# A change to a kernel

A Trainium2 kernel in raw Bass for eight cores. Each change is traced through the code before it is run; then its result is given, and at the end why.

## The inputs

From the reference program:

~~~python
kernel_name = 'mk_macaron_d1_jaxref_1024_1448ea'
def setup_inputs(seed: int = 0):
    np.random.seed(seed)
    _w = jnp.asarray
    def _L0_attn_setup():
        import jax, jax.numpy as jnp
        import numpy as np
        DIM = 1024
        DIM_HEAD = 128
        HEADS = 8
        DIM_INNER = DIM_HEAD * HEADS
        key = jax.random.key(seed)
        k_x, k_qkv, k_out = jax.random.split(key, 3)
        x = jax.random.normal(k_x, (2, 2048, DIM), dtype=jnp.float32)
        gamma = jnp.ones((DIM,), dtype=jnp.float32)
        w_qkv = jax.random.uniform(k_qkv, (DIM_INNER * 3, DIM), dtype=jnp.float32, minval=-1.0, maxval=1.0) / np.sqrt(DIM)
        w_out = jax.random.uniform(k_out, (DIM, DIM_INNER), dtype=jnp.float32, minval=-1.0, maxval=1.0) / np.sqrt(DIM_INNER)
        return {'x': x, 'gamma': gamma, 'w_qkv': w_qkv, 'w_out': w_out}
    _L0_attn_in = _L0_attn_setup()
    def _L0_ffn_setup():
        import jax, jax.numpy as jnp
        import numpy as np
        LORA_DIM = 16
        LORA_TOKEN_INDEX = 1
        B, S, D, H = (4, 2048, 1024, 4096)
        key = jax.random.key(seed)
        ks = jax.random.split(key, 6)
        x = jax.random.normal(ks[0], (B, S, D), dtype=jnp.float32)
        W1 = jax.random.normal(ks[1], (H, D), dtype=jnp.float32) * 0.02
        b1 = jnp.zeros((H,), dtype=jnp.float32)
        W2 = jax.random.normal(ks[2], (D, H), dtype=jnp.float32) * 0.02
        b2 = jnp.zeros((D,), dtype=jnp.float32)
        scale = jnp.asarray(0.001, dtype=jnp.float32)
        return {'x': x, 'W1': W1, 'b1': b1, 'W2': W2, 'b2': b2, 'scale': scale}
    _L0_ffn_in = _L0_ffn_setup()
    _d = {
        "L0_attn_x": _L0_attn_in["x"],
        "L0_attn_gamma": _L0_attn_in["gamma"],
        "L0_attn_w_qkv": _L0_attn_in["w_qkv"],
        "L0_attn_w_out": _L0_attn_in["w_out"],
        "L0_ffn_W1": _L0_ffn_in["W1"],
        "L0_ffn_b1": _L0_ffn_in["b1"],
        "L0_ffn_W2": _L0_ffn_in["W2"],
        "L0_ffn_b2": _L0_ffn_in["b2"],
        "L0_ffn_scale": _L0_ffn_in["scale"],
    }
    _x0 = _d["L0_attn_x"]
    _d["L0_attn_x"] = jax.random.normal(jax.random.fold_in(jax.random.key(seed), 1), (16, 2048, 1024), dtype=_x0.dtype)
    del _x0
    return _d
~~~

## The kernel

This version passes the check below. Parts that the changes do not touch are left out, as marked.

~~~python
import contextlib
import numpy as np
import ml_dtypes
import concourse.bass as bass
import concourse.mybir as mybir
F32 = mybir.dt.float32
BF16 = mybir.dt.bfloat16
AF = mybir.ActivationFunctionType
ALU = mybir.AluOpType
AX = mybir.AxisListType
bfnp = ml_dtypes.bfloat16
DM = 1024
S = 2048
BPC = 2
H = 4096
CC = 8
HC = 32
# ... lines 18 to 24 left out
LN_EPS = 1e-5
QO0, K0, V0 = 0, 5 * S, 8 * S
NSLAB = 24
SLABW = 4096
SM_B1, SM_GAM, SM_B2, SM_SCALE, SM_W = 0, HC, HC + CC, HC + 2 * CC, HC + 2 * CC + 1
# ... lines 30 to 48 stand in the diff
        self.sem, self.step, self.known = sem, step, known
        self.seen, self.n = {}, 0
    def up(self, key):
        self.n += self.step
        self.seen[key] = self.n
        return self.step
    def at(self, key):
        return self.known[key] if self.known is not None else 1
COMPUTE_SIGS = (
# ... lines 58 to 64 stand in the diff
def fresh(st, seq, ti):
    return ti == 0 and not (st == "f1" and seq > 0)
def quads(st, seq, ti):
# ... lines 68 to 77 stand in the diff
    return st == "f1" and seq == 0 and n0 < NT
def applied_by_pool(st, seq, n0, cc):
    return cold(st, seq, n0) and 4 <= cc < 7
# ... lines 81 to 88 left out
def weight_uses():
    out = []
    for seq in range(BPC):
        for st in ("f1", "at", "f2"):
# ... lines 93 to 96 left out
            for ti in range(2):
                for q in range(8):
                    out.append((("w1", st, seq, ti, q), q))
                for oc in range(8):
                    out.append((("w2", st, seq, ti, oc), 8 + oc))
    return out
USES = weight_uses()
USE_NO = {name: n for n, (name, _) in enumerate(USES)}
FEED = [n for n, (name, _) in enumerate(USES) if name[0] != "at"]
# ... lines 106 to 112 stand in the diff
FIRST += [("q", 0, 3), ("k", 0, 3)] + [("v", 0, t) for t in range(12, 16)]
LATER = [("q", 1, 3), ("k", 1, 3)]
LATER += [(kind, h, nb) for kind, h in (("q", 2), ("k", 2), ("q", 3), ("k", 3), ("q", 4), ("k", 4)) for nb in range(4)]
LATER += [("v", 1, t) for t in range(16)]
PART0 = [("p0", qb, oc) for qb in (2, 3) for oc in range(CC)]
for _h in range(5, HEADS):
    LATER += [(kind, _h, nb) for kind in "qk" for nb in range(4)]
# ... lines 120 to 128 stand in the diff
    def __init__(self):
        self.items, self.now, self.due, self.open, self.norm_at = [], 0.0, [], False, 0.0
    def settle(self):
        later, held = [], False
        for t, item in sorted(self.due, key=lambda d: d[0]):
            if t <= self.now and not (self.open and item[0] in ("norm", "bound")) and not (held and item[0] == "sq"):
                self.items.append(item)
            else:
                held = held or item[0] == "norm"
# ... lines 138 to 177 left out
    for ui, (h, qb) in enumerate(UNITS):
# ... lines 179 to 220 left out
def emit(tables):
    nc = bass.Bass("TRN2", target_bir_lowering=False)
    C = host_constants()
# ... lines 224 to 226 left out
    smallh = nc.dram_tensor("smallh", [128, SM_W], F32, kind="ExternalInput").ap()
    evd = nc.dram_tensor("evd", [2, 2, 16, DM], BF16, kind="Internal").ap()
    consts = {k: nc.inline_tensor(v, name=k).ap() for k, v in C.items()}
    with contextlib.ExitStack() as ctx:
        def sb(name, shape, dtype):
            return ctx.enter_context(nc.sbuf_tensor(name, shape, dtype))
# ... lines 233 to 242 left out
        ev = [sb(f"ev{i}", [128, 512], BF16) for i in range(2)]
# ... lines 244 to 246 left out
        small = sb("small", [128, SM_W], F32)
        b2half = sb("b2half", [128, CC], F32)
        ident = sb("ident", [128, 128], BF16)
        meanb = sb("meanb", [128, 128], BF16)
        onesb = sb("onesb", [128, 128], BF16)
        meanf = sb("meanf", [128, 128], F32)
        partb = sb("partb", [128, 128], BF16)
        tri = sb("tri", [128, 128], BF16)
        cols = sb("cols", [128, 6], F32)
        nrm = sb("nrm", [128, 2], F32)
        nrd = sb("nrd", [128, 8], F32)
        nrx = sb("nrx", [128, 4], F32)
# ... lines 259 to 265 left out
        evt = [pb[:, 1024 * i: 1024 * (i + 1)].bitcast(F32) for i in range(4)]
        ps = [ctx.enter_context(nc.psum_tensor(f"ps{i}", [128, 512], F32)) for i in range(8)]
        p7b = ps[7][:, :].bitcast(BF16)
        g = {}
        for name in COMPUTE_SIGS:
            g[name] = Sig(ctx.enter_context(nc.semaphore(name=name)), 1, tables.get(name))
        for name in DMA_SIGS:
            g[name] = Sig(ctx.enter_context(nc.semaphore(name=name)), 16, tables.get(name))
        def rsl(cc, t0, w=512):
            return R[:, cc * S + t0: cc * S + t0 + w]
        def xsl(st, cc, n0, w=512):
            slot = (n0 // 512) if st == "at" else (n0 // 512) % 2
            c0 = slot * 4096 + cc * 512 + n0 % 512
# ... lines 279 to 281 left out
        def r_ready(e, st, seq, n0, cc):
# ... lines 283 to 290 left out
            else:
                qb = n0 // 512
                if qb < 2:
# ... lines 294 to 299 stand in the diff
        def evicter(kind, h):
            return "proj_evd" if h >= (1 if kind == "v" else 2) else "proj_ev"
# ... lines 302 to 311 left out
        def four_squares(st, seq, n0):
            return n0 < NT and st != "at" and fresh(st, seq, 0)
        def sq_place(st, seq, n0, cc):
            if four_squares(st, seq, n0):
                return xn[:, 4096 + (cc % 4) * 512: 4608 + (cc % 4) * 512]
            return sqt[:, (cc % 2) * 512:(cc % 2 + 1) * 512]
# ... lines 318 to 324 stand in the diff
            return oddc[(2 * seq + (st == "f2")) % 2]
        def released(n):
            name = USES[n][0]
            if name[0] == "w1":
# ... lines 329 to 343 left out
        def tensor_program(pe):
            freed = {}
            def bank_free(b):
                if b in freed:
                    name, key = freed[b]
                    pe.wait_ge(g[name].sem, g[name].at(key))
            def ln_mean(st, seq, n0):
                k = (st, seq, n0)
                src, _, _, b, _ = ln_places(st, n0)
                bank_free(b)
                if pool_sum(st, seq, n0):
                    pe.wait_ge(g["addp"].sem, g["addp"].at((k, 6)))
                else:
                    pe.wait_ge(g["add"].sem, g["add"].at((k, 6)))
                pe.matmul(ps[b][:, :], meanf[:, :], src[:, :], start=True, stop=True).then_inc(
                    g["sum_mm"].sem, g["sum_mm"].up(k))
                freed[b] = ("sub", (k, CC - 1))
            def ln_square(st, seq, n0, cc):
                k = (st, seq, n0)
                b = ln_places(st, n0)[4]
                if cc == 0:
                    bank_free(b)
                pe.wait_ge(g["sq"].sem, g["sq"].at((k, cc)))
                pe.matmul(ps[b][:, :], meanb[:, :], sq_place(st, seq, n0, cc), start=(cc == 0), stop=(cc == CC - 1)).then_inc(g["sq_mm"].sem, g["sq_mm"].up((k, cc)))
                freed[b] = ("var", k)
            def turn_tokens(st, seq):
                pe.wait_ge(g["tok"].sem, g["tok"].at((st, seq)))
                bank_free(7)
                for cc in range(CC):
                    i = pe.transpose(p7b[0:16, cc * 128:(cc + 1) * 128], tk[:, cc * 16:(cc + 1) * 16], ident[:, :])
                i.then_inc(g["tr_mm"].sem, g["tr_mm"].up((st, seq)))
                freed[7] = ("lq_ev", (st, seq))
# ... lines 376 to 384 stand in the diff
                    return
                a, b = norms
# ... lines 387 to 405 left out
            def ffn(st, seq):
                f = (st, seq)
                for ti in range(2):
                    t0 = ti * NT
                    base = USE_NO[("w1", st, seq, ti, 0)]
                    for n, (q, nh) in enumerate(quads(st, seq, ti)):
# ... lines 412 to 418 stand in the diff
                            for i in range(4):
                                if c0 == 0:
                                    bank_free(i)
                                for cc in range(c0, c1):
                                    if i == 0 and cc % 4 == 0:
                                        pe.wait_ge(g["wbt"].sem, g["wbt"].at((use, cc // 4)))
# ... lines 425 to 429 left out
                                if c1 == CC:
                                    m.then_inc(g["h_mm"].sem, g["h_mm"].up((f, ti, q, nh, i)))
# ... lines 432 to 437 left out
                    for n in range(16):
                        oc, nh = n // 2, n % 2
# ... lines 440 to 443 left out
                        pe.wait_ge(g["gelu"].sem, g["gelu"].at((f, ti, 7, nh, 3)))
                        for k in range(HC):
                            if k % 16 == 0:
                                pe.wait_ge(g["wbt"].sem, g["wbt"].at((use, k // 16)))
                            m = pe.matmul(ps[b][:, :], wt[:, k * 128:(k + 1) * 128], h_act(k // 4 + 8 * (k % 4), nh),
                                          start=(k == 0), stop=(k == HC - 1))
                            if k % 8 == 7:
                                if k == HC - 1:
                                    m.then_inc(g["w2_mm"].sem, g["w2_mm"].up((f, ti, oc, nh)))
                                w2_side(st, seq, ti, n, k // 8)
                        freed[b] = ("w2_ev", (f, ti, oc, nh))
            def start():
# ... lines 456 to 461 stand in the diff
            def attn(seq):
                wo = {}
                def out_projection(qb, oc, b, f0, f1, first, last):
# ... lines 465 to 473 left out
                    if last and f1 == HPH:
                        m.then_inc(g["op_mm"].sem, g["op_mm"].up((seq, "p0", qb, oc)))
                        freed[b] = ("resa", (seq, "p0", qb, oc))
                    elif last:
                        m.then_inc(g["op_mm"].sem, g["op_mm"].up((seq, qb, oc)))
                        freed[b] = ("ope" if tail_on_pool(qb, oc) else "resa", (seq, qb, oc))
                pe.wait_ge(g["late"].sem, g["late"].at("all"))
                turn, scoring, groups = 0, False, 0
                for item in SCHED:
# ... lines 483 to 486 left out
                    if what == "proj":
# ... lines 488 to 497 left out
                        for cc in range(4 * half, 4 * half + 4):
# ... lines 499 to 501 left out
                            else:
                                c0 = cc * 512 + (h % 4) * 128
# ... lines 504 to 553 left out
                    elif what == "pv":
                        _, h, qb, kt, gi, ui = item
                        w0 = 128 * max(0, kt - 4 * qb)
                        ob, p0 = 3 + ui % 2, (gi % 8) * 512
# ... lines 558 to 566 left out
                    elif what == "sum":
# ... lines 568 to 570 left out
                        for j in range(4):
                            kt = 4 * batch + j
                            w0 = 128 * max(0, kt - 4 * qb)
                            p0 = ((gi - 3 + j) % 8) * 512
# ... lines 575 to 577 left out
                            else:
                                m = pe.matmul(ps[5][32 * j:32 * j + 32, w0:512], onesb[:, 0:32],
                                              pb[:, p0 + w0:p0 + 512], start=(batch == 0), stop=(batch == qb))
                        m.then_inc(g["rs_mm"].sem, g["rs_mm"].up((seq, ui, batch)))
# ... lines 582 to 605 stand in the diff
                ffn("f1", seq)
                attn(seq)
                ffn("f2", seq)
        def scalar_program(act):
            held = {}
# ... lines 611 to 613 left out
            def ln_square(st, seq, n0, cc):
                k = (st, seq, n0)
                r_ready(act, st, seq, n0, cc)
                slot = f"xq{cc % 4}" if four_squares(st, seq, n0) else f"sqt{cc % 2}"
                free(slot)
                act.activation(sq_place(st, seq, n0, cc), rsl(cc, n0), AF.Square).then_inc(g["sq"].sem, g["sq"].up((k, cc)))
                held[slot] = [("sq_mm", (k, cc))]
            def ln_musq(st, seq, n0):
                k = (st, seq, n0)
                _, mus, _, b, _ = ln_places(st, n0)
                if mus is tA:
                    free("tA")
                act.wait_ge(g["sum_mm"].sem, g["sum_mm"].at(k))
                act.activation(mus[:, :], ps[b][:, :], AF.Square).then_inc(g["musq"].sem, g["musq"].up(k))
            def ln_rstd(st, seq, n0):
# ... lines 629 to 633 left out
                act.activation(dev[:, :], mus[:, :], AF.Ln, bias=cols[:, 1:2] if st == "at" else cols[:, 0:1]).then_inc(
# ... lines 635 to 639 left out
            def ln_squares(st, seq, n0, cc0=0, cc1=CC):
                for cc in range(cc0, cc1):
                    ln_square(st, seq, n0, cc)
            def tokens(st, seq):
                lt = lt_place(st, seq)
# ... lines 645 to 648 left out
                act.copy(lt, p7b[0:16, :]).then_inc(g["lt_ev"].sem, g["lt_ev"].up((st, seq)))
                free(f"odd{(2 * seq + (st == 'f2')) % 2}")
                odd = tk[:, :].rearrange("p (c t) -> p c t", c=CC)[:, :, 1:16:2].rearrange("p c i -> p i c")
                act.mul(odd_at(st, seq)[:, :].rearrange("p (i c) -> p i c", c=CC), odd, scol).then_inc(
# ... lines 653 to 655 left out
                act.dma_start(evd[par][0], lt).then_inc(g["evw"].sem, g["evw"].up((st, seq)))
                if not fresh(st, seq, 0):
                    act.wait_ge(g["evw"].sem, g["evw"].at((st, seq)))
                act.copy(sqt[0:16, :].rearrange("t (b s o) -> t b s o", b=2, s=4),
                         p7b[0:16, :].rearrange("t (b o s) -> t b s o", b=2, s=4)).then_inc(
                    g["lq_ev"].sem, g["lq_ev"].up((st, seq)))
                act.wait_ge(g["lq_ev"].sem, g["lq_ev"].at((st, seq)))
# ... lines 663 to 684 stand in the diff
                mean_copy(st, seq, 512)
                ln_rstd(st, seq, 512)
            def mean_copy(st, seq, n0):
                act.copy(evt[n0 // 512][:, :], ps[ln_places(st, n0)[3]][:, :]).then_inc(
                    g["mcopy"].sem, g["mcopy"].up((st, seq, n0)))
            def ffn(st, seq):
                f = (st, seq)
                for ti in range(2):
                    for n, (q, nh) in enumerate(quads(st, seq, ti)):
                        for i in range(4):
                            hc = 4 * q + i
                            act.wait_ge(g["h_mm"].sem, g["h_mm"].at((f, ti, q, nh, i)))
                            act.activation(h_act(hc, nh), ps[i][:, :], AF.Gelu, bias=b1c[:, hc:hc + 1]).then_inc(
                                g["gelu"].sem, g["gelu"].up((f, ti, q, nh, i)))
                    norms = next_norms(st, seq, ti)
                    for n in range(16):
                        oc, nh = n // 2, n % 2
                        act.wait_ge(g["w2_mm"].sem, g["w2_mm"].at((f, ti, oc, nh)))
                        if n == 0 and st == "f2" and ti == 0:
                            act.wait_ge(g["resp"].sem, g["resp"].at((seq, 3, CC - 1)))
                        if n >= 2:
                            act.wait_ge(g["res"].sem, g["res"].at((seq, st, oc - 1, ti * NT + nh * 512)))
                        act.activation(evt[n % 2][:, :], ps[n % 4][:, :], AF.Identity, scale=0.5,
                                       bias=b2half[:, oc:oc + 1]).then_inc(
                            g["w2_ev"].sem, g["w2_ev"].up((f, ti, oc, nh)))
# ... lines 710 to 735 left out
            def attn(seq):
                act.wait_ge(g["res"].sem, g["res"].at((seq, "f1", CC - 1, S - 512)))
                turn, scoring, groups = 0, False, 0
                for item in SCHED:
# ... lines 740 to 744 left out
                    if what == "proj" and item[4] == 1:
# ... lines 746 to 759 left out
                        if groups == 2:
                            ln_musq("at", seq, 1536)
                        if groups == 5:
                            ln_rstd("at", seq, 1536)
                        groups += 1
# ... lines 765 to 770 stand in the diff
                            act.wait_ge(g["rs_mm"].sem, g["rs_mm"].at((seq, ui, qb)))
                        else:
                            act.wait_ge(g["comb"].sem, g["comb"].at((seq, ui)))
                        act.activation(rec[:, :], ps[5][:, :], AF.Ln).then_inc(g["take"].sem, g["take"].up((seq, ui)))
# ... lines 775 to 777 left out
                    elif what == "root":
                        h = item[1]
                        act.wait_ge(g["nprod"].sem, g["nprod"].at((seq, h, 1)))
                        act.activation(nrx[:, 3:4], nrx[:, 2:3], AF.Ln, scale=float(DM * DM), bias=cols[:, 1:2]).then_inc(
                            g["nln"].sem, g["nln"].up((seq, h)))
                        act.wait_ge(g["nln"].sem, g["nln"].at((seq, h)))
                        act.activation(nrx[:, 3:4], nrx[:, 3:4], AF.Exp, scale=0.5).then_inc(
                            g["nsqrt"].sem, g["nsqrt"].up((seq, h)))
                    elif what == "s":
                        _, h, qb, kt, gi, ui = item
                        w0 = 128 * max(0, kt - 4 * qb)
                        p0 = (gi % 8) * 512
# ... lines 790 to 794 left out
                        act.activation(pb[:, p0 + w0:p0 + 512], ps[S_BANK[gi % 3]][:, w0:512], AF.Exp,
                                       bias=negm[:, h:h + 1]).then_inc(g["exp"].sem, g["exp"].up((seq, gi)))
# ... lines 797 to 821 stand in the diff
                    front("f1", 0)
                ffn("f1", seq)
                attn(seq)
                ffn("f2", seq)
        def vector_program(dve):
            held = {}
# ... lines 828 to 830 left out
            def ln_add(st, seq, n0, j):
                k = (st, seq, n0)
                t = ln_places(st, n0)[0]
                if j == 0 and st != "at":
                    r_ready(dve, st, seq, n0, 0)
                if j == 0 or st == "at" or cold(st, seq, n0):
                    r_ready(dve, st, seq, n0, j + 1)
                if j == 0:
                    if t is tB:
                        free("tB")
                        held["tB"] = [("sum_mm", k)]
                    else:
                        free("tC")
                    i = dve.tensor_add(t[:, :], rsl(0, n0), rsl(1, n0))
                else:
                    dve.wait_ge(g["add"].sem, g["add"].at((k, j - 1)))
                    i = dve.tensor_add(t[:, :], t[:, :], rsl(j + 1, n0))
                i.then_inc(g["add"].sem, g["add"].up((k, j)))
# ... lines 849 to 851 left out
            def ln_var(st, seq, n0):
# ... lines 853 to 856 left out
                dve.tensor_sub(mus[:, :], ps[b][:, :], mus[:, :]).then_inc(g["var"].sem, g["var"].up(k))
            def ln_one(st, seq, n0, cc):
                k = (st, seq, n0)
                _, _, dev, b, _ = ln_places(st, n0)
                if cc == 0:
                    dve.wait_ge(g["rstd"].sem, g["rstd"].at(k))
                    free("tB")
                    free("xn")
                t = tB if cc % 2 == 0 else tA
                mine = [c for c in range(cc) if c % 2 == cc % 2 and not applied_by_pool(st, seq, n0, c)]
                if mine:
                    dve.wait_ge(g["xnd"].sem, g["xnd"].at((st, seq, n0, mine[-1])))
                dve.tensor_sub(t[:, :], rsl(cc, n0), ps[b][:, :]).then_inc(g["sub"].sem, g["sub"].up((k, cc)))
                dve.wait_ge(g["sub"].sem, g["sub"].at((k, cc)))
                if st == "at":
                    i = dve.scalar_tensor_tensor(xsl(st, cc, n0), t[:, :], gamc[:, cc:cc + 1], dev[:, :], ALU.mult,
                                                 ALU.mult)
                else:
                    i = dve.tensor_mul(xsl(st, cc, n0), t[:, :], dev[:, :])
                i.then_inc(g["xnd"].sem, g["xnd"].up((st, seq, n0, cc)))
                held["tB"] = [("xnd", (st, seq, n0, CC - 1))]
                if dev is tC:
                    held["tC"] = [("xnd", (st, seq, n0, CC - 1))]
# ... lines 880 to 896 left out
            def make(n, half):
                kind, st, seq, ti, j = USES[n][0]
                if half == 0:
                    if even_on_pe(n):
                        dve.wait_ge(g["even_mm"].sem, g["even_mm"].at(n))
                    else:
                        dve.wait_ge(g[f"ev{n % 2}"].sem, g[f"ev{n % 2}"].at(n))
                    dve.wait_ge(g["odd"].sem, g["odd"].at((st, seq)))
                    if n >= 3:
                        name, key = released(n - 3)
                        dve.wait_ge(g[name].sem, g[name].at(key))
                dve.wait_ge(g[f"fl{half}"].sem, g[f"fl{half}"].at(n))
                odd = odd_at(st, seq)
                i0 = j // 2 + (4 if kind == "w2" else 0)
                for k in range(4):
                    cc = half * 4 + k
                    i = dve.scalar_tensor_tensor(wb[n % 3][:, cc * 512:(cc + 1) * 512], even_place(n)[:, :],
                                                 odd[:, i0 * 8 + cc: i0 * 8 + cc + 1],
                                                 F[half][:, k * 512:(k + 1) * 512], ALU.mult, ALU.add)
                i.then_inc(g["wbt"].sem, g["wbt"].up((n, half)))
            def make_slab(n):
                make(n, 0)
                make(n, 1)
            def w2_side(st, seq, ti, n):
# ... lines 921 to 947 left out
                if ahead < len(USES) and USES[ahead][0][0] != "at":
                    make(ahead, n % 2)
            def ffn(st, seq):
                f = (st, seq)
                for ti in range(2):
# ... lines 953 to 958 stand in the diff
                        else:
                            make(base + 1, 0)
                            ln_one(st, seq, 512, 0)
                            make(base + 1, 1)
                        ln_apply(st, seq, 512, 1 if cold(st, seq, 512) else 0)
# ... lines 964 to 967 left out
                    for n in range(16):
                        oc, nh = n // 2, n % 2
                        n0 = t0 + nh * 512
                        dve.wait_ge(g["w2_ev"].sem, g["w2_ev"].at((f, ti, oc, nh)))
                        dve.tensor_add(rsl(oc, n0), rsl(oc, n0), evt[n % 2][:, :]).then_inc(
                            g["res"].sem, g["res"].up((seq, st, oc, n0)))
                        w2_side(st, seq, ti, n)
            def start():
# ... lines 976 to 982 left out
                ln_one("f1", 0, 0, 3)
                make(0, 1)
                ln_var("f1", 0, 512)
                ln_one("f1", 0, 0, 7)
# ... lines 987 to 992 stand in the diff
                    ln_one("at", seq, 1024, cc)
                    if cc == 2:
# ... lines 995 to 1000 stand in the diff
                    if what == "s" and not scoring:
                        scoring, turn = True, 0
                    if what in ("op", "p0", "norm", "bound"):
                        rot = (6, 7) if scoring else (0, 1, 2)
                        b = rot[turn % len(rot)]
                    if what == "proj" and item[4] == 1:
# ... lines 1007 to 1009 left out
                        if evicter(kind, h) == "proj_evd":
# ... lines 1011 to 1018 left out
                            else:
                                c0 = kcol(h, nb * 512) if kind == "k" else vcol(h, nb)
# ... lines 1021 to 1028 left out
                    elif what == "sq":
# ... lines 1030 to 1034 left out
                        c0 = qcol(h, nb) if kind == "q" else kcol(h, nb * 512)
                        dve.tensor_mul(nsq[nb], arena[:, c0:c0 + 512], arena[:, c0:c0 + 512]).then_inc(
                            g["nsq"].sem, g["nsq"].up((seq, kind, h, nb)))
                    elif what == "norm":
# ... lines 1039 to 1045 left out
                        if kind == "q" and held.get("nrd"):
                            dve.wait_ge(g["bnd_mm"].sem, g["bnd_mm"].at(held["nrd"]))
                        dve.tensor_scalar_mul(nrd[:, 4 * w:4 * w + 4], cols[:, 2:6], nrm[:, w:w + 1]).then_inc(
                            g["nmask"].sem, g["nmask"].up((seq, kind, h)))
                        held["nrd"] = (seq, h)
                    elif what == "bound":
# ... lines 1052 to 1054 left out
                        dve.reduce_max(nrx[:, 0:2], ps[b][:, 0:8].rearrange("p (w j) -> p w j", j=4), AX.X).then_inc(
                            g["nprod"].sem, g["nprod"].up((seq, h, 0)))
                        dve.wait_ge(g["nprod"].sem, g["nprod"].at((seq, h, 0)))
                        dve.tensor_mul(nrx[:, 2:3], nrx[:, 0:1], nrx[:, 1:2]).then_inc(
# ... lines 1059 to 1066 left out
                    elif what == "split":
                        _, h, qb, ui = item
                        dve.wait_ge(g["rs_mm"].sem, g["rs_mm"].at((seq, ui, qb)))
                        dve.tensor_copy(hi, ps[5][:, :]).then_inc(g["hi"].sem, g["hi"].up((seq, ui)))
                        dve.wait_ge(g["hi"].sem, g["hi"].at((seq, ui)))
                        dve.tensor_sub(lo, ps[5][:, :], hi).then_inc(g["lo"].sem, g["lo"].up((seq, ui)))
                    elif what == "out":
# ... lines 1074 to 1078 left out
                        dve.tensor_mul(arena[:, o0:o0 + 512], ps[3 + ui % 2][:, :], rec[:, :]).then_inc(
                            g["oaev"].sem, g["oaev"].up((seq, ui)))
# ... lines 1081 to 1097 stand in the diff
                ffn("f1", seq)
                attn(seq)
                ffn("f2", seq)
        def gpsimd_program(pool):
            held = {}
            def attn_load(n):
                sig, key = released(n - 3)
                pool.wait_ge(g[sig].sem, g[sig].at(key))
                ld = g[f"wc{n % 3}"]
                pool.dma_start(wb[n % 3][:, :], wall[USES[n][1]], max_dma_last_dim=4096).then_inc(ld.sem, ld.up(n))
            def ln_add(st, seq, n0, j):
                k = (st, seq, n0)
                t = ln_places(st, n0)[0]
                if cold(st, seq, n0) and j == 0:
                    r_ready(pool, st, seq, n0, 0)
                r_ready(pool, st, seq, n0, j + 1)
                if j == 0:
                    if st == "f2":
                        pool.wait_ge(g["nrm_mm"].sem, g["nrm_mm"].at((seq, "k", HEADS - 1)))
                    i = pool.tensor_add(t[:, :], rsl(0, n0), rsl(1, n0))
                else:
                    pool.wait_ge(g["addp"].sem, g["addp"].at((k, j - 1)))
                    i = pool.tensor_add(t[:, :], t[:, :], rsl(j + 1, n0))
                i.then_inc(g["addp"].sem, g["addp"].up((k, j)))
            def ln_apply(st, seq, n0):
                dev = ln_places(st, n0)[2]
                pool.wait_ge(g["mcopy"].sem, g["mcopy"].at((st, seq, n0)))
                pool.wait_ge(g["rstd"].sem, g["rstd"].at((st, seq, n0)))
                if n0 > 0:
                    pool.wait_ge(g["even_mm"].sem, g["even_mm"].at(1))
                    pool.wait_ge(g["evw"].sem, g["evw"].at((st, seq)))
                for cc in range(CC):
                    if applied_by_pool(st, seq, n0, cc):
                        t = evt[2]
                        if held.get("t"):
                            pool.wait_ge(g["xnp"].sem, g["xnp"].at(held["t"]))
                        pool.tensor_sub(t[:, :], rsl(cc, n0), evt[n0 // 512][:, :]).then_inc(
                            g["subp"].sem, g["subp"].up((st, seq, n0, cc)))
                        pool.wait_ge(g["subp"].sem, g["subp"].at((st, seq, n0, cc)))
                        pool.tensor_mul(xsl(st, cc, n0), t[:, :], dev[:, :]).then_inc(
# ... lines 1138 to 1143 stand in the diff
                ln_apply("f1", 0, 512)
            def attn(seq):
                first = USE_NO[("at", seq, 0, 2)]
                slab_of = {("at", seq, hh, m): n for n, (name, _) in enumerate(USES) for hh in range(2) for m in range(4)
# ... lines 1148 to 1150 left out
                pool.wait_ge(g["late"].sem, g["late"].at("all"))
                for item in SCHED:
# ... lines 1153 to 1159 left out
                    elif what == "s" and item[3] >= 4 * item[2]:
                        _, h, qb, kt, gi, ui = item
                        c0 = (gi % 8) * 512 + 128 * (kt - 4 * qb)
                        pool.wait_ge(g["exp"].sem, g["exp"].at((seq, gi)))
                        pool.tensor_mul(pb[:, c0:c0 + 128], pb[:, c0:c0 + 128], tri[:, :]).then_inc(
                            g["mask"].sem, g["mask"].up((seq, gi)))
# ... lines 1166 to 1178 stand in the diff
                for ti in range(2):
                    if seq + 1 == BPC and ti == 1:
                        continue
                    for oc in range(CC):
                        pool.wait_ge(g["res"].sem, g["res"].at((seq, "f2", oc, ti * NT + 512)))
# ... lines 1184 to 1195 left out
        def sync_program(sp):
# ... lines 1197 to 1203 left out
            def even_load(k, n):
                kind, st, seq, ti, j = USES[n][0]
                par, t, q = (2 * seq + (st == "f2")) % 2, 2 * (j // 2), 0
                sig = g["evw"]
                if kind == "w2":
                    t, q, sig = t + 8, 1, g["evq"]
                sp.wait_ge(sig.sem, sig.at((st, seq)))
                before = [m for m in FEED[:k] if m % 2 == n % 2 and not even_on_pe(m)]
                if before:
                    sp.wait_ge(g["wbt"].sem, g["wbt"].at((before[-1], 1)))
                ld = g[f"ev{n % 2}"]
                sp.dma_start(ev[n % 2][:, :],
                             evd[par][q][t:t + 1, (j % 2) * 512:(j % 2 + 1) * 512].broadcast_to([128, 512])).then_inc(
                    ld.sem, ld.up(n))
            x_block(0)
            for k, n in enumerate(FEED):
# ... lines 1220 to 1244 stand in the diff
                    n0 = NT + nh * 512
                    sp.wait_ge(g["res"].sem, g["res"].at((BPC - 1, "f2", oc, n0)))
                    sp.dma_start(outT[BPC - 1][oc][:, n0:n0 + 512], rsl(oc, n0)).then_inc(last.sem, last.up((oc, nh)))
            sp.wait_ge(last.sem, last.n)
# ... lines 1249 to 1285 left out
    for core in range(x.shape[0] // BPC):
# ... lines 1287 to 1295 left out
    return np.ascontiguousarray(np.concatenate(outs, axis=0))
# ... lines 1297 to 1302 left out
~~~

## The check

Each version is built for the chip and then run in the instruction-level simulator with its race detector on. The run must end, and the outputs must be finite and agree with the reference within bounds. A version can fail by a data race, a semaphore race, a deadlock, NaN or inf, wrong values, a read of memory that it has not written, or a refusal by the build. The simulator fills memory that was never written with NaN and refuses most reads of bytes that still belong to an earlier tile.

## Change 1, to the kernel above

~~~diff
--- before.py
+++ after.py
@@ -30,19 +30,13 @@
 def host_constants():
     c = {}
     c["ident_bf"] = np.eye(128, dtype=bfnp)
-    c["mean_bf"] = np.full((128, 128), 1.0 / DM, bfnp)
-    c["ones_bf"] = np.ones((128, 128), bfnp)
-    c["part_bf"] = np.full((128, 128), 1.0 / 32, bfnp)
-    c["mean_f32"] = np.full((128, 128), 1.0 / DM, np.float32)
     j = np.arange(128)[None, :]
     k = np.arange(128)[:, None]
     c["tri_bf"] = np.where(j >= k, 1.0, 0.0).astype(bfnp)
-    cols = np.zeros((128, 6), np.float32)
-    cols[:, 0] = LN_EPS
-    cols[:, 1] = 1e-30
+    mask = np.zeros((128, 4), np.float32)
     for i in range(4):
-        cols[32 * i, 2 + i] = 1.0
-    c["cols_f32"] = cols
+        mask[32 * i, i] = 1.0
+    c["mask_f32"] = mask
     return c
 class Sig:
     def __init__(self, sem, step, known):
@@ -58,7 +52,7 @@
     "sum_mm", "sq_mm", "tr_mm", "even_mm", "h_mm", "w2_mm", "proj_mm", "nrm_mm", "s_mm", "rs_mm", "pv_mm", "op_mm",
     "sq", "musq", "lnv", "rstd", "lt_ev", "odd", "gelu", "w2_ev", "proj_ev", "proj_evd", "nsq", "bnd_mm", "nmask", "nln", "nsqrt", "exp", "b2h",
     "add", "var", "sub", "xnd", "res", "nmax", "nprod", "nneg", "recip", "hi", "lo", "comb", "take", "oaev", "mask", "tsub", "tok", "lq_ev", "addp", "ope", "resp", "resa", "wbt",
-    "warm", "mcopy", "subp", "xnp",
+    "cst", "warm", "mcopy", "subp", "xnp",
 )
 DMA_SIGS = ("ini", "late", "xp0", "xp1", "xp2", "xp3", "xr0", "xr1", "xr2", "xr3", "evw", "evq", "ev0", "ev1", "xs2", "fl0", "fl1", "wc0", "wc1", "wc2", "last") + tuple(
     f"xl{i}" for i in range(8)) + tuple(f"st{i}" for i in range(8))
@@ -68,10 +62,10 @@
     if fresh(st, seq, ti):
         return [(0, 0), (1, 0), (0, 1), (1, 1)] + [(q, nh) for q in range(2, 8) for nh in range(2)]
     return [(q, nh) for q in range(8) for nh in range(2)]
-def chunk_steps(st, seq, ti, q):
-    if fresh(st, seq, ti) and q == 0:
+def chunk_steps(st, seq, ti, q, nh):
+    if fresh(st, seq, ti) and q == 0 and (st == "f1" or nh == 1):
         return [(0, 1), (1, 2), (2, 3), (3, 4), (4, 5), (5, 6), (6, 8)]
-    if fresh(st, seq, ti) and q == 1:
+    if fresh(st, seq, ti) and q == 1 and nh == 0:
         return [(0, 4), (4, 8)]
     return [(0, 8)]
 def cold(st, seq, n0):
@@ -106,7 +100,11 @@
 AHEAD = 3
 UNITS = [(h, qb) for h in range(HEADS) for qb in range(4)]
 def even_on_pe(n):
-    return n < 2
+    kind, st, seq, ti, j = USES[n][0]
+    return kind == "w1" and fresh(st, seq, ti) and j < 2
+def even_bank(n):
+    kind, st, seq, ti, j = USES[n][0]
+    return ((5, 4) if st == "f1" else (4, 6))[j]
 FIRST = [("v", 0, t) for t in range(8)]
 FIRST += [(kind, h, nb) for kind in "qk" for h in range(2) for nb in range(2)]
 FIRST += [("q", 0, 2), ("k", 0, 2), ("q", 1, 2), ("k", 1, 2)] + [("v", 0, t) for t in range(8, 12)]
@@ -120,9 +118,9 @@
     LATER += [PART0.pop(0) for _ in range((4, 4, 2)[_h - 5])]
 LATER += PART0
 HALVES = [(6, 6, 6, 6)] + [(6, 4, 5, 5)] * 5 + [(6, 5, 5, 2), (3, 3, 8, 8)]
-TAIL = [(qb, oc) for qb in (1, 2, 3) for oc in range(CC)]
+TAIL = [(qb, oc) for oc in range(CC) for qb in (1, 2)] + [(3, oc) for oc in range(CC)]
 def tail_on_pool(qb, oc):
-    return qb >= 2
+    return qb == 2 or (qb == 3 and oc % 2 == 1)
 def gathered(qb):
     return qb >= 2
 class Order:
@@ -294,6 +292,8 @@
                     e.wait_ge(g["resa"].sem, g["resa"].at((seq, qb, cc)))
                 else:
                     e.wait_ge(g["resp"].sem, g["resp"].at((seq, qb, CC - 1)))
+                    if qb == 3:
+                        e.wait_ge(g["resa"].sem, g["resa"].at((seq, 3, CC - 2)))
         def evicted(e, seq, kind, h, nb):
             name = evicter(kind, h)
             e.wait_ge(g[name].sem, g[name].at((seq, kind, h, nb)))
@@ -318,7 +318,7 @@
         def pool_sum(st, seq, n0):
             return (st == "f2" and n0 < NT) or (cold(st, seq, n0) and n0 > 0)
         def even_place(n):
-            return ps[5 - n] if even_on_pe(n) else ev[n % 2]
+            return ps[even_bank(n)] if even_on_pe(n) else ev[n % 2]
         def lt_place(st, seq):
             return xn[0:16, 6144:7168] if fresh(st, seq, 0) else sqt[0:16, :]
         def odd_at(st, seq):
@@ -376,9 +376,10 @@
             def even_row(n):
                 _, st, seq, ti, j = USES[n][0]
                 pe.wait_ge(g["lt_ev"].sem, g["lt_ev"].at((st, seq)))
-                pe.matmul(ps[5 - n][:, :], ident[0:16, 0:1].broadcast_to([16, 128]),
+                bank_free(even_bank(n))
+                pe.matmul(ps[even_bank(n)][:, :], ident[0:16, 0:1].broadcast_to([16, 128]),
                           lt_place(st, seq)[:, j * 512:(j + 1) * 512], start=True, stop=True).then_inc(g["even_mm"].sem, g["even_mm"].up(n))
-                freed[5 - n] = ("wbt", (n, 1))
+                freed[even_bank(n)] = ("wbt", (n, 1))
             def w2_side(st, seq, ti, n, t):
                 norms = next_norms(st, seq, ti)
                 if norms is None:
@@ -412,7 +413,7 @@
                         use = base + q
                         wt = wb[use % 3]
                         n0 = t0 + nh * 512
-                        steps = chunk_steps(st, seq, ti, q)
+                        steps = chunk_steps(st, seq, ti, q, nh)
                         if len(steps) == 1:
                             pe.wait_ge(g["xnd"].sem, g["xnd"].at((st, seq, n0, CC - 1)))
                         for c0, c1 in steps:
@@ -456,6 +457,7 @@
                 for cc in range(CC):
                     ln_square("f1", 0, 0, cc)
                 ln_mean("f1", 0, 0)
+                pe.wait_ge(g["ini"].sem, g["ini"].at("all"))
                 turn_tokens("f1", 0)
                 even_row(0)
                 even_row(1)
@@ -582,24 +584,30 @@
                         freed[5] = ("take", (seq, ui))
                     elif what == "comb":
                         _, h, qb, ui = item
+                        if ui == len(UNITS) - 1:
+                            for cc in range(4):
+                                ln_square("f2", seq, 0, cc)
                         pe.wait_ge(g["hi"].sem, g["hi"].at((seq, ui)))
                         pe.wait_ge(g["lo"].sem, g["lo"].at((seq, ui)))
                         pe.matmul(ps[5][:, :], partb[:, :], hi, start=True, stop=False)
                         pe.matmul(ps[5][:, :], partb[:, :], lo, start=False, stop=True).then_inc(
                             g["comb"].sem, g["comb"].up((seq, ui)))
+                ln_mean("f2", seq, 0)
                 for n, (qb, oc) in enumerate(TAIL):
                     bank_free(n % 4)
                     out_projection(qb, oc, n % 4, 0 if qb == 1 else HPH, HEADS, True, True)
-                    for n0, c0, c1 in {0: ((0, 0, 4),), 2: ((0, 4, 8),), 15: ((512, 0, 4),), 20: ((512, 4, 8),)}.get(n, ()):
-                        for cc in range(c0, c1):
-                            ln_square("f2", seq, n0, cc)
-                    if n == 1:
-                        ln_mean("f2", seq, 0)
-                    if n == 5:
+                    for cc in {1: (4, 5), 2: (6, 7)}.get(n, ()):
+                        ln_square("f2", seq, 0, cc)
+                    for cc in {11: (0, 1), 13: (2, 3), 15: (4, 5), 17: (6,), 19: (7,)}.get(n, ()):
+                        ln_square("f2", seq, 512, cc)
+                    if n == 7:
                         turn_tokens("f2", seq)
-                    if n == 17:
+                    if n == 12:
+                        even_row(USE_NO[("w1", "f2", seq, 0, 0)])
+                    if n == 21:
                         ln_mean("f2", seq, 512)
-            pe.wait_ge(g["ini"].sem, g["ini"].at("all"))
+                        even_row(USE_NO[("w1", "f2", seq, 0, 1)])
+            pe.wait_ge(g["cst"].sem, g["cst"].at("all"))
             for seq in range(BPC):
                 if seq == 0:
                     start()
@@ -663,22 +671,24 @@
                 act.dma_start(evd[par][1], sqt[0:16, :]).then_inc(g["evq"].sem, g["evq"].up((st, seq)))
                 held["sqt0"] = held["sqt1"] = [("evq", (st, seq))]
                 held["lt"] = [("evw", (st, seq))]
-                if cold(st, seq, 0):
-                    held["lt"].append(("even_mm", 1))
+                if fresh(st, seq, 0):
+                    held["lt"].append(("even_mm", USE_NO[("w1", st, seq, 0, 1)]))
                 held[f"odd{par}"] = [("wbt", (USE_NO[("w2", st, seq, 1, 7)], 1))]
             def front(st, seq):
+                act.wait_ge(g["cst"].sem, g["cst"].at("warm"))
+                act.activation(nrx[:, 0:1], nrx[:, 1:2], AF.Ln).then_inc(g["warm"].sem, g["warm"].up(0))
+                ln_squares(st, seq, 0, 0, 4)
                 ini = g["ini"]
-                for dst, src in ((meanb, consts["mean_bf"]), (cols, consts["cols_f32"]), (meanf, consts["mean_f32"]),
-                                 (ident, consts["ident_bf"]), (small, smallh)):
+                for dst, src in ((ident, consts["ident_bf"]), (small, smallh)):
                     act.dma_start(dst[:, :], src).then_inc(ini.sem, ini.up("all"))
-                act.wait_ge(ini.sem, ini.at("all"))
-                act.activation(nrx[:, 0:1], cols[:, 0:1], AF.Ln).then_inc(g["warm"].sem, g["warm"].up(0))
-                act.mul(b2half[:, :], small[:, SM_B2:SM_B2 + CC], 0.5).then_inc(g["b2h"].sem, g["b2h"].up(0))
-                act.wait_ge(g["b2h"].sem, g["b2h"].at(0))
-                ln_squares(st, seq, 0)
+                ln_squares(st, seq, 0, 4, CC)
+                act.wait_ge(g["cst"].sem, g["cst"].at("all"))
                 ln_musq(st, seq, 0)
                 mean_copy(st, seq, 0)
                 ln_rstd(st, seq, 0)
+                act.wait_ge(ini.sem, ini.at("all"))
+                act.mul(b2half[:, :], small[:, SM_B2:SM_B2 + CC], 0.5).then_inc(g["b2h"].sem, g["b2h"].up(0))
+                act.wait_ge(g["b2h"].sem, g["b2h"].at(0))
                 tokens(st, seq)
                 ln_squares(st, seq, 512)
                 ln_musq(st, seq, 512)
@@ -765,6 +775,8 @@
                     elif what == "tail":
                         _, h, qb, ui = item
                         rec = tA if ui % 2 == 0 else tB
+                        if ui == len(UNITS) - 1:
+                            ln_squares("f2", seq, 0, 0, 4)
                         if ui >= 2:
                             act.wait_ge(g["oaev"].sem, g["oaev"].at((seq, ui - 2)))
                         if not gathered(qb):
@@ -797,25 +809,23 @@
                 held["sqt0"] = held["sqt1"] = [("comb", (seq, 31))]
                 held["tA"] = [("oaev", (seq, 31))]
                 held["rstd"] = []
-                ln_squares("f2", seq, 0)
+                ln_squares("f2", seq, 0, 4, CC)
                 ln_musq("f2", seq, 0)
                 ln_rstd("f2", seq, 0)
+                copied = [t for t in TAIL if tail_on_pool(*t)]
                 for n, (qb, oc) in enumerate(TAIL):
-                    if tail_on_pool(qb, oc):
-                        i = n - 8
-                        act.wait_ge(g["op_mm"].sem, g["op_mm"].at((seq, qb, oc)))
-                        if i >= 4:
-                            q4, o4 = [t for t in TAIL if tail_on_pool(*t)][i - 4]
-                            act.wait_ge(g["resp"].sem, g["resp"].at((seq, q4, o4)))
-                        act.copy(evt[i % 4][:, :], ps[n % 4][:, :]).then_inc(g["ope"].sem, g["ope"].up((seq, qb, oc)))
-                    if n == 5:
+                    if not tail_on_pool(qb, oc):
+                        continue
+                    i = copied.index((qb, oc))
+                    act.wait_ge(g["op_mm"].sem, g["op_mm"].at((seq, qb, oc)))
+                    if i >= 4:
+                        act.wait_ge(g["resp"].sem, g["resp"].at((seq,) + copied[i - 4]))
+                    act.copy(evt[i % 4][:, :], ps[n % 4][:, :]).then_inc(g["ope"].sem, g["ope"].up((seq, qb, oc)))
+                    if i == 2:
                         tokens("f2", seq)
-                    if n in (10, 12):
-                        ln_squares("f2", seq, 512, n - 10, n - 8)
-                    if n in (15, 17):
-                        ln_squares("f2", seq, 512, n - 11, n - 9)
-                    if n == 19:
-                        ln_musq("f2", seq, 512)
+                    for cc in {3: (0, 1), 4: (2,), 5: (3, 4), 6: (5,), 7: (6, 7)}.get(i, ()):
+                        ln_square("f2", seq, 512, cc)
+                ln_musq("f2", seq, 512)
                 ln_rstd("f2", seq, 512)
             for seq in range(BPC):
                 if seq == 0:
@@ -953,6 +963,7 @@
                     t0 = ti * NT
                     base = USE_NO[("w1", st, seq, ti, 0)]
                     if fresh(st, seq, ti):
+                        dve.wait_ge(g["evw"].sem, g["evw"].at((st, seq)))
                         if not cold(st, seq, 512):
                             ln_var(st, seq, 512)
                             make_slab(base + 1)
@@ -987,6 +998,8 @@
             def attn(seq):
                 def residual(key, qb, oc, b):
                     dve.wait_ge(g["op_mm"].sem, g["op_mm"].at(key))
+                    if key == (seq, 3, oc):
+                        dve.wait_ge(g["resa"].sem, g["resa"].at((seq, "p0", 3, oc)))
                     dve.tensor_add(rsl(oc, qb * 512), rsl(oc, qb * 512), ps[b][:, :]).then_inc(
                         g["resa"].sem, g["resa"].up(key))
                 for cc in range(CC):
@@ -995,6 +1008,7 @@
                         ln_var("at", seq, 1536)
                 ln_apply("at", seq, 1536)
                 held["nsq"] = [("xnd", ("at", seq, 1536, CC - 1))]
+                dve.wait_ge(g["late"].sem, g["late"].at("all"))
                 turn, scoring = 0, False
                 for item in SCHED:
                     what = item[0]
@@ -1081,17 +1095,19 @@
                 held["tB"] = [("oaev", (seq, 31))]
                 held["xn"] = [("proj_mm", (seq,) + LAST_PROJ)]
                 slab = USE_NO[("w1", "f2", seq, 0, 0)]
-                for n in range(8):
-                    residual((seq, 1, n), 1, n, n % 4)
-                    if n == 1:
+                for n, (qb, oc) in enumerate(TAIL):
+                    if tail_on_pool(qb, oc):
+                        continue
+                    residual((seq, qb, oc), qb, oc, n % 4)
+                    if (qb, oc) == (1, 1):
                         ln_var("f2", seq, 0)
+                    if (qb, oc) == (1, 2):
                         first_tokens("f2", seq)
-                    if n == 4:
-                        ln_one("f2", seq, 0, 0)
-                        ln_one("f2", seq, 0, 1)
-                for cc in range(2, CC):
-                    ln_one("f2", seq, 0, cc)
-                make_slab(slab)
+                    for cc in {(1, 3): (0, 1), (1, 4): (2,), (1, 5): (3, 4), (1, 6): (5,), (1, 7): (6, 7)}.get((qb, oc), ()):
+                        ln_one("f2", seq, 0, cc)
+                    if (qb, oc) == (3, 2):
+                        make(slab, 0)
+                make(slab, 1)
             for seq in range(BPC):
                 if seq == 0:
                     start()
@@ -1138,6 +1154,14 @@
                             g["xnp"].sem, g["xnp"].up((st, seq, n0, cc)))
                         held["t"] = (st, seq, n0, cc)
             def start():
+                cst = g["cst"]
+                pool.memset(nrx[:, 0:4], 1.0).then_inc(cst.sem, cst.up("warm"))
+                pool.memset(meanb[:, :], 1.0 / DM)
+                pool.memset(meanf[:, :], 1.0 / DM)
+                pool.memset(onesb[:, :], 1.0)
+                pool.memset(partb[:, :], 1.0 / 32)
+                pool.memset(cols[:, 0:1], LN_EPS)
+                pool.memset(cols[:, 1:2], 1e-30).then_inc(cst.sem, cst.up("all"))
                 for j in range(7):
                     ln_add("f1", 0, 512, j)
                 ln_apply("f1", 0, 0)
@@ -1166,13 +1190,13 @@
                     elif what == "op" and item[4] == 0 and item[3] >= 2:
                         ln_add("f2", seq, 0, item[3] - 2)
                 ln_add("f2", seq, 0, 6)
-                for j in range(7):
-                    ln_add("f2", seq, 512, j)
                 for i, (qb, oc) in enumerate([t for t in TAIL if tail_on_pool(*t)]):
                     pool.wait_ge(g["ope"].sem, g["ope"].at((seq, qb, oc)))
                     pool.wait_ge(g["resa"].sem, g["resa"].at((seq, "p0", qb, oc)))
                     pool.tensor_add(rsl(oc, qb * 512), rsl(oc, qb * 512), evt[i % 4][:, :]).then_inc(
                         g["resp"].sem, g["resp"].up((seq, qb, oc)))
+                    if qb == 2 and oc > 0:
+                        ln_add("f2", seq, 512, oc - 1)
             start()
             for seq in range(BPC):
                 attn(seq)
@@ -1220,25 +1244,22 @@
                 name, slab = USES[n]
                 if k == 1:
                     late = g["late"]
-                    for dst, src in ((onesb, consts["ones_bf"]), (partb, consts["part_bf"]), (tri, consts["tri_bf"])):
-                        sp.dma_start(dst[:, :], src).then_inc(late.sem, late.up("all"))
+                    for dst, src in ((tri[:, :], consts["tri_bf"]), (cols[:, 2:6], consts["mask_f32"])):
+                        sp.dma_start(dst, src).then_inc(late.sem, late.up("all"))
                 if 2 <= k < 2 + CC:
                     s = g["xs2"]
                     sp.dma_start(rsl(k - 2, NT, NT), xT[0][k - 2][:, NT:S]).then_inc(s.sem, s.up(k - 2))
-                early = name[:2] == ("w1", "f2") and name[3:] == (0, 0)
-                if not even_on_pe(n) and not early:
+                if not even_on_pe(n):
                     even_load(k, n)
                 for half in range(2):
                     if k > 0:
                         sp.wait_ge(g["wbt"].sem, g["wbt"].at((FEED[k - 1], half)))
-                    if early:
+                    if name[:2] == ("w1", "f2") and name[3:] == (0, 0):
                         sp.wait_ge(g["proj_mm"].sem, g["proj_mm"].at((name[2],) + LAST_PROJ))
                     ld = g[f"fl{half}"]
                     sp.dma_start(F[half][:, :], wall[slab][:, half * 2048:(half + 1) * 2048]).then_inc(ld.sem, ld.up(n))
                     if k == 0 and half == 0:
                         x_block(1)
-                if early:
-                    even_load(k, n)
             last = g["last"]
             for oc in range(CC):
                 for nh in range(2):
~~~

### Trace

1. Hunks in diff order.
 - Constants: five arrays dropped; `mask_f32` [128,4] added.
 - New semaphore `cst`.
 - `chunk_steps` gains `nh`.
 - `even_on_pe` now covers f2 slabs j<2; `even_bank` gives 5,4 for f1 and 4,6 for f2.
 - `TAIL` interleaves qb 1 and 2; odd oc of qb 3 go to the pool, even oc to DVE.
 - `r_ready` for qb 3 adds a `resa` wait.
 - PE: `even_row` with `bank_free`, f2 squares moved into the last `comb`, `ln_mean` before TAIL.
 - ACT: new `front`, four squares in the last `tail`, new tail loop.
 - DVE: waits on `evw` and `late`, new tail loop.
 - Pool: memsets, and the 512 sums interleaved.
 - Sync: `late` carries tri and cols[:,2:6]; `early` is gone.

2. Constants: who writes before the first read? The pool memsets nrx[:,0:4] (`cst`=1), then meanb, meanf, onesb, partb, cols 0 and cols 1 (`cst`=2). Only the last carries the increment. The Trainium skill (GPSIMD reference) says each core takes instructions in turn and an instruction completes only when all eight cores have written. The last completion therefore covers the earlier memsets. The two increments come from one engine and cannot swap. PE waits for `cst` "all" before any matmul. ACT waits for "warm" before Ln on nrx[:,1:2], and for "all" before `ln_rstd` reads cols. DVE reads cols[:,2:6] in "norm" after its new `late` wait. Closed.

3. `ini` now counts two DMAs, 32. PE waits before `turn_tokens`, its first use of ident. ACT waits before b2half and before `tokens` uses scol. PE's squares 0..7 do not need ini, so there is no cycle: ACT squares 4..7 wait for sq_mm 0..3, which need `cst` and ACT's squares 0..3, issued earlier, but not ini. DVE's first reads of small in omitted lines cannot be checked; printed `gamc` reads are in the "at" norm, long after ACT's gelu.

4. Can `even_on_pe` meet a four-field "at" name and fail to unpack? Callers are `make` (itself a five-field unpack, and guarded in `w2_side`), `even_place`, which `make` calls, `even_load` over FEED, and the sync loop over FEED. FEED excludes "at". Closed.

5. `chunk_steps`, f2: (q0,nh0) is one step waiting for xnd 7; (q1,nh0) is (0,4),(4,8); (q0,nh1) is seven steps; (q1,nh1) is one. For cold f1, (q1,nh1) now waits only for xnd 7 while chunks 4 to 6 come from the pool by `xnp`. Quad order is (0,0),(1,0),(0,1),(1,1), so (0,1) has already stepped through those chunks on the same PE queue; the wait per step stands in omitted lines.

6. Even rows, f2. The matmul selects token row 0, columns j*512, as the old load did with t=0 and (j%2)*512. Source is xn[0:16,6144:7168], written by ACT, waited as `lt_ev`. Who overwrites it? DVE's 512 norm writes xn slot 1. It now first waits `evw`, and `make_slab(base+1)` waits `even_mm(base+1)` before `ln_apply`. ACT's squares use 4096..6143, disjoint. Closed.

7. Banks 4 and 6. Bank 4 held pv of unit 31 (3+31%2), and `even_row` at n=12 does `bank_free(4)`. Bank 6 is taken at n=21 after `bank_free(6)`; afterwards both are marked `wbt`. Could bank 6 hold the 512 mean made just before? Then PE would wait for sub 7, behind DVE's `make_slab(base+1)`, which waits for this row: a cycle. `ln_places` is left out, so this cannot be settled.

8. Last unit. ACT's "tail" for ui 31 does squares 0..3 of (f2,0) into xq slots, then waits `comb`; PE's "comb" waits those four, then issues comb. ACT needs R of qb 0, cc 0..3, from earlier "op" items. HALVES ends (3,3,8,8), consistent with eight chunks of two halves over units 30 and 31, the first four in unit 30. Order's body is omitted, but nothing printed puts them after the comb. hi/lo are guarded through the sqt holds, apart from the xq slots. The xn bytes at 4096..6143 were last read by projections, earlier on the PE queue than the scores ACT has consumed.

9. Tail by hand. n=0 (1,0) bank 0; n=1 (2,0) bank 1; ...; n=14 (1,7); n=15 (2,7); n=16..23 (3,0..7). Copied list: (2,oc) at n=1,3,...,15 is i=0..7; (3,1),(3,3),(3,5),(3,7) at n=17,19,21,23 is i=8..11. ACT's `ps[n % 4]` matches PE.
 - PE n=7 needs bank 3 from n=3, ope i=1. `turn_tokens` needs tok from DVE at (1,2), n=4. ACT enters `tokens` after i=2 (n=5) and waits tr_mm at n=7: reachable.
 - DVE at (1,1) does `ln_var`, needing sq_mm 7 (PE n=2) and musq, whose sum_mm precedes TAIL. Reachable.

10. Squares for 512: ACT cc 0,1 at i=3; 2 at i=4; 3,4 at i=5; 5 at i=6; 6,7 at i=7. Slot reuse makes cc 4 wait sq_mm 0 at PE n=11, and i=5 is n=11, already issued. PE n=13 needs cc 3, done before cc 4. cc 6,7 need sq_mm 2,3 at n=13, while ACT is at n=15. PE n=15 needs cc 5 (n=13), n=19 needs cc 7 (n=15). No cycle.

11. Pool: after (2,oc), oc=1..7, it does j=0..6, seven adds, each behind resa of (1,oc); DVE's resa order implies (1,0) by (1,1). PE's `ln_mean` at n=21 waits addp 6, which needs ope at n=15 and resa at n=14. ACT's wait for resp(i-4) trails by four, reachable.

12. DVE: `make(slab,0)` after (3,2), n=18, waits even_mm (PE n=12), fl0, and release of slab-3. If that release is op_mm of (3,7), can PE get to n=23 while DVE stands there? n=20 needs resa at 16, n=22 needs resa at 18, both issued before the make; n=21 and 23 need ACT. `bank_free(6)` at n=21, if it is the 0-block mean, needs sub 7, done at (1,7). Reachable.

13. qb 3 readiness: resp(3,7) covers odd oc and resa(3,6) covers even ones. Each DVE add waits resa("p0",3,oc); pool adds wait the same. evt reuse in ffn waits resp(seq,3,7), the pool's last. Closed.

14. Sync: f2 slabs j<2 need no ev load; `before` skips them in the same way, and `make` waits `even_mm` for them. Slab j=2 loads after `evw`. F still waits LAST_PROJ. Closed.

15. Weighing: no fault follows from the printed lines. The riskiest new access is the even row read from xn and held in banks 4 and 6; `dve.wait_ge(g["evw"]...)`, the `even_mm` wait in `make` and `bank_free(even_bank(n))` close it. What remains is the omitted bank table and schedule order, where a slip would be a deadlock. The forecast is a pass.

Verdict before the run: it passes the check (chance of passing: 77 in 100).

### Result

The version passed the check. It also gave the right result on a Trainium2 chip.

## Why change 1 passed

A near version failed with a data race:

~~~text
RaceCondition: Serialization hazard (Pool instruction with Q7 core 0 writing SBUF partitions 32-47 then Pool instruction with Q7 core 2 writing SBUF partitions 32-47): the earlier instruction is Pool instruction #14 and engine Pool is only synchronized with Pool instructions through #12 when the current instruction issues; two Q7 cores both reading, or both writing, the same 16 SBUF partitions at the same time can corrupt data and hang the Pool engine (seen on trn2 hardware). Make the Pool engine wait for the earlier instruction's completion before it issues the current one.
Earlier instruction:
[cut]
~~~

From that version to this one (the hunks that bear on the fault; 2 others are left out):

~~~diff
--- before.py
+++ after.py
@@ -34,4 +34,8 @@
     k = np.arange(128)[:, None]
     c["tri_bf"] = np.where(j >= k, 1.0, 0.0).astype(bfnp)
+    mask = np.zeros((128, 4), np.float32)
+    for i in range(4):
+        mask[32 * i, i] = 1.0
+    c["mask_f32"] = mask
     return c
 class Sig:
@@ -1004,4 +1009,5 @@
                 ln_apply("at", seq, 1536)
                 held["nsq"] = [("xnd", ("at", seq, 1536, CC - 1))]
+                dve.wait_ge(g["late"].sem, g["late"].at("all"))
                 turn, scoring = 0, False
                 for item in SCHED:
@@ -1156,10 +1162,5 @@
                 pool.memset(partb[:, :], 1.0 / 32)
                 pool.memset(cols[:, 0:1], LN_EPS)
-                pool.memset(cols[:, 1:2], 1e-30)
-                pool.memset(cols[:, 2:6], 0.0).then_inc(cst.sem, cst.up("zero"))
-                pool.wait_ge(cst.sem, cst.at("zero"))
-                for i in range(4):
-                    m = pool.memset(cols[32 * i:32 * i + 1, 2 + i:3 + i], 1.0)
-                m.then_inc(cst.sem, cst.up("all"))
+                pool.memset(cols[:, 1:2], 1e-30).then_inc(cst.sem, cst.up("all"))
                 for j in range(7):
                     ln_add("f1", 0, 512, j)
@@ -1244,15 +1245,15 @@
                 if k == 1:
                     late = g["late"]
-                    sp.dma_start(tri[:, :], consts["tri_bf"]).then_inc(late.sem, late.up("all"))
+                    for dst, src in ((tri[:, :], consts["tri_bf"]), (cols[:, 2:6], consts["mask_f32"])):
+                        sp.dma_start(dst, src).then_inc(late.sem, late.up("all"))
                 if 2 <= k < 2 + CC:
                     s = g["xs2"]
                     sp.dma_start(rsl(k - 2, NT, NT), xT[0][k - 2][:, NT:S]).then_inc(s.sem, s.up(k - 2))
-                early = name[:2] == ("w1", "f2") and name[3:] == (0, 0)
-                if not even_on_pe(n) and not early:
+                if not even_on_pe(n):
                     even_load(k, n)
                 for half in range(2):
                     if k > 0:
                         sp.wait_ge(g["wbt"].sem, g["wbt"].at((FEED[k - 1], half)))
-                    if early:
+                    if name[:2] == ("w1", "f2") and name[3:] == (0, 0):
                         sp.wait_ge(g["proj_mm"].sem, g["proj_mm"].at((name[2],) + LAST_PROJ))
                     ld = g[f"fl{half}"]
~~~

The place where the change could most easily break is the constant setup on Pool. In the near version the last memsets, `pool.memset(cols[32 * i:32 * i + 1, 2 + i:3 + i], 1.0)`, start at partitions 0, 32, 64 and 96. Q7 cores are counted from the operand's start partition, so for i=1 core 0 writes in partitions 32-47. In a full-width instruction starting at 0, those partitions belong to core 2. The message names that pair of cores. The later instruction is not printed; it is likely the first `tensor_add` of `ln_add("f1", 0, 512, 0)`, before which the printed lines show no wait on a Pool completion.

The wait on "zero" came before the four memsets, so it did not cover them. The rule is the message's; the Trainium skill (GPSIMD Engine Reference) adds that consecutive Pool instructions are no barrier between cores.

In the passing version the printed setup memsets and the `ln_add` operands all start at partition 0, so each core keeps its own 16 partitions. The mask arrives by DMA: `(cols[:, 2:6], consts["mask_f32"])` counts on `late`. DVE, which reads `cols[:, 2:6]` for "norm", first waits `dve.wait_ge(g["late"].sem, g["late"].at("all"))`. The memsets touch only columns 0 and 1, disjoint from that DMA.

The trace in hindsight. The forecast was right. Step 2 decided the constants: it settled their order and DVE's `late` wait, but never asked which partition each Pool operand starts at, the risk the near version shows. Step 10 is false in "PE n=11, already issued": PE issues `ln_square` for cc 0 after the n=11 projection whose `op_mm` ACT awaits, so it may come later; still no cycle. Step 15 ranked the even row riskiest without testing the Pool operands. Steps 3, 5, 7, 8 and 12 leaned on left-out lines or conditionals (`ln_places`, the xnp waits, the schedule, `released`); the pass settles the bank 6 cycle of step 7 and the deadlock doubts of steps 8 and 12 for the simulator.

To carry over. If a DMA replaces the memset, check that its reader waits for it.
